# Layer-norm transposes evacuated from PSUM by the Scalar engine instead of the Vector engine, with the first max pieces started four pieces later

A Trainium2 kernel in raw Bass, reviewed for correctness before it was run.

## The reference

~~~python
import numpy as np
import jax
import jax.numpy as jnp
def _softmax(x, axis=-1):
    return jax.nn.softmax(x, axis=axis)
def _gelu(x):
    return jax.nn.gelu(x, approximate=True)
def _silu(x):
    return jax.nn.silu(x)
def _sigmoid(x):
    return jax.nn.sigmoid(x)
def _layernorm(x, axis=-1, eps=1e-05):
    m = jnp.mean(x, axis=axis, keepdims=True)
    v = jnp.var(x, axis=axis, keepdims=True)
    return (x - m) / jnp.sqrt(v + eps)
def _scatter_add(tgt, idx, src, axis=0):
    return tgt.at[idx].add(src)
def _segment_sum(src, seg, n):
    return jax.ops.segment_sum(src, seg, n)
kernel_name = 'mk_flamingo_gated_d1_seqx_r4_ca9f71'
def setup_inputs(seed: int=0):
    np.random.seed(seed)
    _w = jnp.asarray
    def _rec_inputs():
        import jax
        import jax.numpy as jnp
        _rk = jax.random.key(seed)
        x = -0.0002928 + 1 * jax.random.normal(jax.random.fold_in(_rk, 1), (4, 512, 256), jnp.float32)
        _lenS = 512 - jax.random.randint(jax.random.fold_in(_rk, 7), (4,), 0, max(1, 512 // 4) + 1, jnp.int32)
        _lenS2 = 1601 - jax.random.randint(jax.random.fold_in(_rk, 8), (4,), 0, max(1, 1601 // 4) + 1, jnp.int32)
        _ctx_512P = jax.random.normal(jax.random.fold_in(_rk, 11), (4, 16, 128), jnp.float32)
        _ctx_512c = jax.random.dirichlet(jax.random.fold_in(_rk, 511), 0.3 * jnp.ones((16,), jnp.float32), (4, 1601))
        _ctx_512t = jnp.einsum('bsk,bkd->bsd', _ctx_512c, _ctx_512P)
        _ctx_512t = _ctx_512t * jax.lax.rsqrt(jnp.mean(jnp.square(_ctx_512t)) + 1e-12) * 0.953939
        ctx_512 = 0.00222621 + 0.99962 * (_ctx_512t + 0.3 * jax.random.normal(jax.random.fold_in(_rk, 611), (4, 1601, 128), jnp.float32))
        _g = jax.random.normal(jax.random.fold_in(_rk, 9001), (2, 1), jnp.float32)
        _g = jnp.sign(_g) * jnp.maximum(jnp.abs(_g), 1.0) + (_g == 0) * 1.0
        g_xattn = _g[0]
        g_ffn = _g[1]
        return (x, ctx_512, g_xattn, g_ffn)
    x, ctx_512, g_xattn, g_ffn = _rec_inputs()
    def _L0_xattn_setup():
        import jax, jax.numpy as jnp
        import numpy as np
        B, T, TC, C, CC, H = (2, 512, 128, 256, 128, 16)
        D = C // H
        def _heads(t):
            b, l, _ = t.shape
            return t.reshape(b, l, H, D).transpose(0, 2, 1, 3)
        key = jax.random.key(seed)
        ks = jax.random.split(key, 18)
        w = lambda k, i, o: jax.random.normal(k, (i, o), jnp.float32) / np.sqrt(i).astype(np.float32)
        return {'x': jax.random.normal(ks[0], (B, T, C), jnp.float32), 'cross_input': jax.random.normal(ks[1], (B, TC, CC), jnp.float32), 'Wk': w(ks[2], C, C), 'bk': jnp.zeros((C,), jnp.float32), 'Wq': w(ks[3], C, C), 'bq': jnp.zeros((C,), jnp.float32), 'Wv': w(ks[4], C, C), 'bv': jnp.zeros((C,), jnp.float32), 'Wck': w(ks[5], CC, C), 'bck': jnp.zeros((C,), jnp.float32), 'Wcq': w(ks[6], C, C), 'bcq': jnp.zeros((C,), jnp.float32), 'Wcv': w(ks[7], CC, C), 'bcv': jnp.zeros((C,), jnp.float32), 'Wp': w(ks[8], C, C), 'bp': jnp.zeros((C,), jnp.float32)}
    _L0_xattn_all = _L0_xattn_setup()
    _L0_xattn_in = {k: v for k, v in _L0_xattn_all.items() if k in ('Wk', 'bk', 'Wq', 'bq', 'Wv', 'bv', 'Wck', 'bck', 'Wcq', 'bcq', 'Wcv', 'bcv', 'Wp', 'bp')}
    del _L0_xattn_all
    def _L0_ffn_setup():
        import jax, jax.numpy as jnp
        import numpy as np
        H, I, E_ROUTED, TOP_K = (256, 704, 7, 2)
        B, S = (4, 512)
        def _expert(h, g, u, d):
            return jnp.einsum('...i,hi->...h', jax.nn.silu(h @ g.T) * (h @ u.T), d)
        key = jax.random.key(seed)
        ks = jax.random.split(key, 10)
        sc = 0.02
        return {'x': jax.random.normal(ks[0], (B, S, H), dtype=jnp.float32), 'sg': jax.random.normal(ks[1], (I, H), dtype=jnp.float32) * sc, 'su': jax.random.normal(ks[2], (I, H), dtype=jnp.float32) * sc, 'sd': jax.random.normal(ks[3], (H, I), dtype=jnp.float32) * sc, 'rg': jax.random.normal(ks[4], (E_ROUTED, I, H), dtype=jnp.float32) * sc, 'ru': jax.random.normal(ks[5], (E_ROUTED, I, H), dtype=jnp.float32) * sc, 'rd': jax.random.normal(ks[6], (E_ROUTED, H, I), dtype=jnp.float32) * sc, 'wr': jax.random.normal(ks[7], (E_ROUTED, H), dtype=jnp.float32) * sc, 'rb': jnp.zeros((E_ROUTED,), dtype=jnp.float32)}
    _L0_ffn_all = _L0_ffn_setup()
    _L0_ffn_in = {k: v for k, v in _L0_ffn_all.items() if k in ('sg', 'su', 'sd', 'rg', 'ru', 'rd', 'wr', 'rb')}
    del _L0_ffn_all
    return {'x': x, 'ctx_512': ctx_512, 'g_xattn': g_xattn, 'g_ffn': g_ffn, 'L0_xattn_Wk': _L0_xattn_in['Wk'], 'L0_xattn_bk': _L0_xattn_in['bk'], 'L0_xattn_Wq': _L0_xattn_in['Wq'], 'L0_xattn_bq': _L0_xattn_in['bq'], 'L0_xattn_Wv': _L0_xattn_in['Wv'], 'L0_xattn_bv': _L0_xattn_in['bv'], 'L0_xattn_Wck': _L0_xattn_in['Wck'], 'L0_xattn_bck': _L0_xattn_in['bck'], 'L0_xattn_Wcq': _L0_xattn_in['Wcq'], 'L0_xattn_bcq': _L0_xattn_in['bcq'], 'L0_xattn_Wcv': _L0_xattn_in['Wcv'], 'L0_xattn_bcv': _L0_xattn_in['bcv'], 'L0_xattn_Wp': _L0_xattn_in['Wp'], 'L0_xattn_bp': _L0_xattn_in['bp'], 'L0_ffn_sg': _L0_ffn_in['sg'], 'L0_ffn_su': _L0_ffn_in['su'], 'L0_ffn_sd': _L0_ffn_in['sd'], 'L0_ffn_rg': _L0_ffn_in['rg'], 'L0_ffn_ru': _L0_ffn_in['ru'], 'L0_ffn_rd': _L0_ffn_in['rd'], 'L0_ffn_wr': _L0_ffn_in['wr'], 'L0_ffn_rb': _L0_ffn_in['rb']}
def reference(x, ctx_512, g_xattn, g_ffn, L0_xattn_Wk, L0_xattn_bk, L0_xattn_Wq, L0_xattn_bq, L0_xattn_Wv, L0_xattn_bv, L0_xattn_Wck, L0_xattn_bck, L0_xattn_Wcq, L0_xattn_bcq, L0_xattn_Wcv, L0_xattn_bcv, L0_xattn_Wp, L0_xattn_bp, L0_ffn_sg, L0_ffn_su, L0_ffn_sd, L0_ffn_rg, L0_ffn_ru, L0_ffn_rd, L0_ffn_wr, L0_ffn_rb):
    import jax
    import jax.numpy as jnp
    def _L0_xattn_ref(x, cross_input, Wk, bk, Wq, bq, Wv, bv, Wck, bck, Wcq, bcq, Wcv, bcv, Wp, bp):
        import jax, jax.numpy as jnp
        import numpy as np
        B, T, TC, C, CC, H = (2, 512, 128, 256, 128, 16)
        D = C // H
        def _heads(t):
            b, l, _ = t.shape
            return t.reshape(b, l, H, D).transpose(0, 2, 1, 3)
        scale = np.float32(1.0 / np.sqrt(D))
        q = _heads(x @ Wq + bq)
        k = _heads(x @ Wk + bk)
        v = _heads(x @ Wv + bv)
        att = jnp.einsum('bhqd,bhkd->bhqk', q, k) * scale
        causal = jnp.tril(jnp.ones((T, T), bool))
        att = jnp.where(causal[None, None], att, -jnp.inf)
        y = jnp.einsum('bhqk,bhkd->bhqd', jax.nn.softmax(att, axis=-1), v)
        qc = _heads(x @ Wcq + bcq)
        kc = _heads(cross_input @ Wck + bck)
        vc = _heads(cross_input @ Wcv + bcv)
        attc = jnp.einsum('bhqd,bhkd->bhqk', qc, kc) * scale
        y = y + jnp.einsum('bhqk,bhkd->bhqd', jax.nn.softmax(attc, axis=-1), vc)
        y = y.transpose(0, 2, 1, 3).reshape(x.shape[0], T, C)
        return y @ Wp + bp
    def _L0_ffn_ref(x, sg, su, sd, rg, ru, rd, wr, rb):
        import jax, jax.numpy as jnp
        import numpy as np
        H, I, E_ROUTED, TOP_K = (256, 704, 7, 2)
        B, S = (4, 512)
        def _expert(h, g, u, d):
            return jnp.einsum('...i,hi->...h', jax.nn.silu(h @ g.T) * (h @ u.T), d)
        shared_out = _expert(x, sg, su, sd)
        logits = x @ wr.T + rb
        probs = jax.nn.softmax(logits, axis=-1)
        scores, idx = jax.lax.top_k(probs, TOP_K)
        scores = scores / scores.sum(axis=-1, keepdims=True)
        w = jnp.sum(scores[..., None] * jax.nn.one_hot(idx, E_ROUTED, dtype=x.dtype), axis=-2)
        out = shared_out
        for e in range(E_ROUTED):
            out = out + w[..., e:e + 1] * _expert(x, rg[e], ru[e], rd[e])
        return out
    x = x + jnp.tanh(g_xattn[0]) * _L0_xattn_ref(_layernorm(x, axis=-1), ctx_512, L0_xattn_Wk, L0_xattn_bk, L0_xattn_Wq, L0_xattn_bq, L0_xattn_Wv, L0_xattn_bv, L0_xattn_Wck, L0_xattn_bck, L0_xattn_Wcq, L0_xattn_bcq, L0_xattn_Wcv, L0_xattn_bcv, L0_xattn_Wp, L0_xattn_bp)
    x = x + jnp.tanh(g_ffn[0]) * _L0_ffn_ref(_layernorm(x, axis=-1), L0_ffn_sg, L0_ffn_su, L0_ffn_sd, L0_ffn_rg, L0_ffn_ru, L0_ffn_rd, L0_ffn_wr, L0_ffn_rb)
    return x
_drawn_inputs = setup_inputs
def setup_inputs(seed=0):
    import zlib
    import numpy as np
    out = dict(_drawn_inputs(seed))
    spreads = {'L0_xattn_bk': (0.0, 2.0),
     'L0_xattn_bq': (0.0, 0.757),
     'L0_xattn_bv': (0.0, 0.1),
     'L0_xattn_bck': (0.0, 2.0),
     'L0_xattn_bcq': (0.0, 0.513),
     'L0_xattn_bcv': (0.0, 0.1),
     'L0_xattn_bp': (0.0, 0.1),
     'L0_ffn_rb': (0.0, 0.8)}
    factors = {'L0_ffn_rg': 3.334,
     'L0_ffn_ru': 3.29,
     'L0_ffn_rd': 3.293,
     'L0_ffn_wr': 4.006,
     'L0_ffn_sg': 2.79}
    for name, (base, spread) in spreads.items():
        noise = np.random.default_rng([zlib.crc32(name.encode()), seed]).standard_normal(out[name].shape)
        drawn = base * np.exp(spread * noise) if base else spread * noise
        out[name] = jnp.asarray(drawn.astype(out[name].dtype))
    for name, factor in factors.items():
        out[name] = (out[name] * factor).astype(out[name].dtype)
    return out
~~~

## The kernel before

This version passed the check below.

Parts that the change does not touch are left out, as marked.

~~~python
from contextlib import ExitStack
import numpy as np
import concourse.bass as bass
from concourse import mybir
F32 = mybir.dt.float32
BF16 = mybir.dt.bfloat16
U32 = mybir.dt.uint32
ACT = mybir.ActivationFunctionType
ALU = mybir.AluOpType
AX_X = mybir.AxisListType.X
P = 128
B, T, C = 4, 512, 256
TC, CC = 1601, 128
H, D = 16, 16
NB = 4
NS = NB + 2
NU = B * H
TT = T // P
NT = B * TT
CT = -(-TC // P)
CTAIL = TC - (CT - 1) * P
VT = TT + CT
NE, I = 7, 704
TOP = 2
E8 = NE + 1
CUTS = [(i, min(P, I - i)) for i in range(0, I, P)]
IT = len(CUTS)
WHOLE, REST = divmod(I, P)
SHARED_CUTS = [(i, min(P, I - i)) for i in range(0, I, P)]
assert len(SHARED_CUTS) == IT == WHOLE + 1 and 2 * REST == P
WE = 4 * I + IT * C
NTOK = B * T
NSLOT = (NTOK * TOP + NE * (P - 1)) // P
SHARED = NE
ROUTE_WIDTHS = [P, P, P, NT, E8 * E8, NSLOT, NSLOT + 1, NT, 1]
ROUTE_COLS = sum(ROUTE_WIDTHS)
ROUTE_AT = [(sum(ROUTE_WIDTHS[:i]), sum(ROUTE_WIDTHS[:i + 1])) for i in range(len(ROUTE_WIDTHS))]
SCALE = float(D) ** -0.5
EPS = 1e-5
LOW = -1e30
KROWS = 6 * D
MROWS = 2
VW = 32
CHUNK = 512
NCH = TC // CHUNK
TAIL = TC - NCH * CHUNK
CROSS_PIECES = [("cross", qt, j) for qt in range(TT) for j in range(NCH)]
MAX_PIECES = (CROSS_PIECES[0:1] + [("tail",), ("left", 1)] + CROSS_PIECES[1:4] + [("diag",)] + CROSS_PIECES[4:11]
              + [("left", 3)] + CROSS_PIECES[11:])
NMAX = len(MAX_PIECES)
NDVE = NMAX - 1
DIAG = MAX_PIECES.index(("diag",))
LEFT = {1: [(1, 0), (2, P)], 3: [(3, 0)]}
X, Y = True, False
GROUPS = [[(X, 0, 0), (X, 1, 512)], [(X, 2, 0), (Y, 0, 512)], [(X, 3, 0), (X, 4, 512)], [(X, 5, 0), (Y, 1, 512)],
          [(X, 6, 0), (X, 7, 512)], [(X, 8, 0), (X, 12, 512)], [(X, 9, 0), (X, 10, 512)],
          [(X, 11, 0), (Y, 2, 512), (Y, 3, 768)]]
BUFFER = [0, 1, 2, 3, 4, 5, 2, 3]
BUF_AT = [2048, 3072, 0, 1024, 4096, 5120]
BUF_END = 6144
NG = len(GROUPS)
PHASES = [[(X, 0), (X, 1), (X, 2), (Y, 0)], [(X, 3), (X, 4), (X, 5), (Y, 1)],
          [(X, 6), (X, 7), (X, 8), (X, 12)], [(X, 9), (X, 10), (X, 11), (Y, 2), (Y, 3)]]
NPH = len(PHASES)
EXPS_BY = [2, 4, 6, NG]
MASKS_BY = [1, 2, 2, TT]
MASKED = [(0, 1), (1, 3), (2, 7), (3, 7)]
WHERE = {(c, kt): BUF_AT[BUFFER[g]] + c0 for g, grp in enumerate(GROUPS) for c, kt, c0 in grp}
NR = 4
VR = 2
NQ = 5
CROSS, SELF, REST_SUMS = (0, 1, 2), 3, 4
CPAD = CT * P
KSIZE, QSIZE = (T + CPAD) // 2, T
BACK = 2
DONE = NMAX - BACK
MAXED = NMAX + DONE
NREDUCED = NU * NDVE - (MAXED - 2)
LN_SUMS_AT, LN_STD_AT, LN_ROWS_AT = [15, 20, 20, 20], [10, 15, 15, 15], [8, 11, 11, 11]
def numbered(order):
    out, maxes, scores = [], 0, 0
    for word in order.split():
        if word == "max":
            out.append(("max", maxes))
            maxes += 1
        elif word == "score":
# ... lines 87 to 90 left out
        else:
            out.append((word,))
    assert maxes == NMAX and scores == NG
    return out
PE_ORDER = numbered("max score max score max values3 "
                    "max score max score rows max max max values0 "
                    "max max score max score max max values1 "
                    "spare max score max score max rest values2")
FIRST_SCORES = [item for item in PE_ORDER if item[0] == "score" and item[1] < 2]
FIRST_ORDER = FIRST_SCORES + [item for item in PE_ORDER if item not in FIRST_SCORES]
ENTRIES = [item for item in PE_ORDER if item[0] in ("max", "spare", "rest")]
RING = 3
assert len(ENTRIES) % RING == 0
XN_BANK = [0, 1, 4, 5, 6, 7, 4, 5]
GH = P // D
NGRP = NU // GH
BEGUN = GH - 2
TURNS = NGRP - 1
DENS_IN, RECIP_IN, SUMS_IN, OUT_IN, RECIP_AT = 3, 4, 6, 7, 6
assert GH % NR == 0 and BEGUN >= 2
def group_of(u):
    done = u - BEGUN
    return divmod(done, GH) if 0 <= done < GH * TURNS else (None, None)
def run_steps(step):
    for u in range(NU):
        step(u, u % NR, u > 0, u + 1 < NU, u + 2 < NU, *group_of(u))
FIRST_AHEAD = 16
AHEAD = 10
WARM = 28
TURN_AHEAD = 4
PREP_CHUNKS = [(0, 401), (401, 801), (801, 1201), (1201, 1601)]
def width(cross, kt):
    return T if cross else T - kt * P
def program(nc, a):
    ctx = ExitStack()
    with ctx:
        def sb(name, shape, dt=F32):
            return ctx.enter_context(nc.sbuf_tensor(name, shape, dt))
        def sem(name):
            return ctx.enter_context(nc.semaphore(name))
        q_parts = nc.dram_tensor("q_parts", (NU, D, 3, 2 * T), BF16, kind="Internal").ap()
        k_parts = nc.dram_tensor("k_parts", (NU, D, 3, T + TC), BF16, kind="Internal").ap()
        o_parts = nc.dram_tensor("o_parts", (NU, NQ * VW, T), F32, kind="Internal").ap()
        recip_rows = nc.dram_tensor("recip_rows", (NGRP, 2, GH, T), F32, kind="Internal").ap()
        xn_rows = nc.dram_tensor("xn_rows", (NTOK, C), F32, kind="Internal").ap()
        ps = ctx.enter_context(nc.psum_tensor("ps", [P, 7, 512], F32))
        ps7 = ctx.enter_context(nc.psum_tensor("ps7", [P, 512], F32))
        x = sb("x", [P, NT, C])
        xnT = sb("xnT", [P, B, 2, T])
        yT = xnT[:, :, :, :].rearrange("p b k t -> p (b k) t")
        shared = sb("shared", [P, NT * C])
        xn = shared[:, :].rearrange("p (t c) -> p t c", t=NT)
        parts = [("values", NU * VT * D), ("big", B * TC), ("kst", (NR - 1) * KSIZE), ("qst", (NR - 1) * QSIZE),
                 ("vst", VR * VT * VW), ("wq", 6 * C), ("wck", C), ("wv", 2 * C), ("wcv", C), ("res", NB * 512)]
        place, end = {}, 0
        for part, n in parts:
            place[part] = (end, end + n)
            end += n
        arena = sb("arena", [P, max(end, (NE + 1) * WE)])
        def region(part):
            return arena[:, place[part][0]:place[part][1]]
# ... lines 152 to 194 left out
        DW = T // D
# ... lines 196 to 247 left out
        LEAD = NT // 2
        running = lanes[:, 4 * P:4 * P + 2 * (LEAD + NT) * E8].rearrange("p (b t e) -> p b t e", b=2, t=LEAD + NT)
        table = rt(NSLOT)
        empty = rt(NSLOT)
        result_at = rt(NSLOT)
        weights = arena[:, 0:(NE + 1) * WE].rearrange("p (e w) -> p e w", e=NE + 1)
        wgus = weights[:, SHARED, 0:4 * I].rearrange("p (k i) -> p k i", k=2)
        wds = weights[:, SHARED, 4 * I:WE].rearrange("p (i c) -> p i c", i=IT)
        LENT = 3
        hT = [h.rearrange("p (i t) -> p i t", i=IT) for h in (
            arena[:, LENT * WE:LENT * WE + IT * T], shared[:, 0:IT * T], work[:, :], shared[:, 0:IT * T])]
        HT_TILES = IT * T // C
        xg = wp
        yt = bv
        QUARTER, PIECE = P // 4, C // 4
        back = bv[:, 2, 0:NSLOT]
        row_at = bv[:, 2, NSLOT:2 * NSLOT].bitcast(U32)
        xgT = work[:, 0:4 * P].rearrange("p (b k t) -> p b k t", b=2, k=2)
        hidT = work[:, 4 * P:4 * P + 2 * WHOLE * P].rearrange("p (b i t) -> p b i t", b=2, i=WHOLE)
        hid_rest = work[:, WHOLE * T:WHOLE * T + 2 * P].rearrange("p (b t) -> p b t", b=2)
        gu_of = weights[:, :, 0:4 * I].rearrange("p e (j k i) -> p e j k i", j=2, k=2)
        HALF = WHOLE - 1
        gu = weights[:, SHARED, 0:4 * HALF * P].rearrange("p (j k i) -> p j k i", j=2, k=2)
        gu_last = weights[:, SHARED, 4 * HALF * P:4 * I].rearrange("p (k i) -> p k i", k=2)
        names = ("loaded first_load bias_load early late masks_load x_first seq1 seq2 seq3 setup_done ln_done std_ready sqrt_done prep_mm prep_freed hi_done mid_done "
                 "split_done scr0 scr1 scr2 scr3 scr4 scr5 stack0 stack1 stack2 stack3 v_ready qk_done exp_done pv_done max_mm max_red diag_in diag_masked diag_max mx_clear mcols_clear "
                 "m_all m_hi m_split rows_tr rows_evac rows_ready masked o_evac o_even o_odd rest_evac rest_even rest_odd parts_free den_in num_in den_half den_sum den_third num_half num_third num_sum recip_done recip_out recip_in y_cross y_self y_done dve_chain "
                 "pool_chain proj_mm xn_turned xn_freed x2_ready tanh_done bias_gated x_biased wr_ready logits_mm logits_out logits_turned gap_ready exp2_done "
                 "first_rows rows_out took_ready counts_mm counts_out lane_ready table_mm table_out "
                 "shared_load routed_load route_load up_mm silu_done h_done rest_zeros down_mm acc_done gathered0 gathered1 xT_ready "
                 "copied up2_mm silu2_done h2_done down2_mm y_ready scattered based routed rows_ready2").split()
        S = {n: sem(n) for n in names}
        scr = [S[f"scr{i}"] for i in range(NS)]
        stack = [S[f"stack{i}"] for i in range(NR)]
        sequence = [S["x_first"], S["seq1"], S["seq2"], S["seq3"]]
        gathered = [S["gathered0"], S["gathered1"]]
        o_written = [S["o_even"], S["o_odd"]]
        rest_written = [S["rest_even"], S["rest_odd"]]
        block = ctx.enter_context(nc.Block())
        def bank_of(*item):
            return (ps[:, 4, :], ps[:, 5, :], ps7[:, :])[ENTRIES.index(item) % RING]
        rows_bank = ps[:, 6, 0:P]
        NPROJ = 6
        def proj_bank(t):
            if t >= 2 * NPROJ:
                return (ps[:, 4, 0:C], ps[:, 5, 0:C], ps[:, 6, 0:C], ps7[:, 0:C])[t % TT]
            return (ps[:, 4, 0:C], ps[:, 5, 0:C], ps7[:, 0:C], ps[:, 2, 0:C], ps[:, 3, 0:C], ps[:, 6, 0:C])[t % NPROJ]
        def xn_bank(n):
            return ps7[:, :] if XN_BANK[n] == 7 else ps[:, XN_BANK[n], :]
# ... lines 297 to 325 left out
        for b in range(1, B):
            later_loads.append((*sequences(b, b + 1), sequence[b]))
            for c0, c1 in ((b * TC, b * TC + TC // 2), (b * TC + TC // 2, (b + 1) * TC)):
                later_loads.append((ctxT[:, c0:c1], a["ctxT"][:, c0:c1], sequence[b]))
            if b == 1:
                later_loads += [(*load, S["masks_load"]) for load in mask_loads]
            if b == B - 2:
                later_loads += [(*load, S["late"]) for load in late_loads]
        FIRST_LOADS, BIASES, EARLY, LOADED, MASKS, LATE = [16 * len(l) for l in (
            first_loads, bias_loads, early_loads, weight_loads, mask_loads, late_loads)]
        def mixed(some, others):
            return [p for _, p in sorted([((i + 0.5) / len(l), p) for l in (some, others) for i, p in enumerate(l)])]
        contexts = [mixed([("split", b, 3, hf, c0, c1) for hf in range(2) for c0, c1 in PREP_CHUNKS],
                          [("value", b, t) for t in range(TT, VT)]) for b in range(B)]
        own = [mixed([("split", b, t, hf, 0, T) for t in range(3) for hf in range(2)],
                     [("value", b, t) for t in range(TT)]) for b in range(B)]
        turns = [[("turn", b, k) for k in range(2)] for b in range(B)]
        sections = [contexts[0][:FIRST_AHEAD] + turns[0] + contexts[0][FIRST_AHEAD:FIRST_AHEAD + TURN_AHEAD]]
        for b in range(B):
            rest = contexts[b][FIRST_AHEAD + TURN_AHEAD if b == 0 else AHEAD:] + (contexts[b + 1][:AHEAD] if b < B - 1 else [])
            section = mixed(rest, own[b])
            if b < B - 1:
                section = section[:-TURN_AHEAD] + turns[b + 1] + section[-TURN_AHEAD:]
            sections.append(section)
        pieces = sections[0] + sections[1] + sections[2] + mixed(
            sections[3] + sections[4], [("max", c // NMAX, c % NMAX) for c in range(MAXED)])
        split_of = {}
        for n, p in enumerate(pieces):
            if p[0] == "split":
                split_of[n] = len(split_of)
        NSPLIT = len(split_of)
        NPREP = 7
        def prep_bank(n):
            return ps[:, (n - len(pieces)) % NPREP, :]
        def prep_clear(eng, bank):
            eng.wait_ge(S["prep_freed"], len(pieces) - NPREP + bank + 1)
        SWITCH = min(s for n, s in split_of.items() if n >= len(sections[0]) + len(sections[1]))
        LOAD_AFTER = [*range(5), *range(6, 6 + 2 * (len(later_loads) - 8), 2)]
        LOAD_AFTER += [max(SWITCH, LOAD_AFTER[-1]) + 6 + 2 * i for i in range(3)]
        def cut_slot(s):
            if s % NS < NB:
                return cut[:, s % NS, :, :]
            at = (0 if s >= SWITCH else B - 1) * TC + (s % NS - NB) * (3 * T // 2)
            return ctxT[:, at:at + 3 * T // 2].bitcast(BF16).rearrange("p (i t) -> p i t", i=3)
        def res_slot(s):
            if s % NS < NB:
                return res[:, s % NS, :]
            b = 0 if s >= SWITCH else B - 1
            return xnT[:, b, s % NS - NB, :]
        def uses(k, before):
            return len(range(k, before, NS))
        FIRST = 1 + max(s for n, s in split_of.items() if pieces[n][1] == 0)
        begin = [min(n for n, p in enumerate(pieces) if p[0] != "max" and p[1] == b) for b in range(B)]
        turn_end = {b: 1 + max(n for n, p in enumerate(pieces) if p[:2] == ("turn", b)) for b in range(B)}
        turn_at = [turn_end[b] - 2 for b in range(B)]
        ROWS_AT = pieces.index(("max", 0, NMAX - 1)) + 8
        REST_OF_FIRST = min(n for n, p in enumerate(pieces) if p[0] == "split" and p[4] >= first_cols
                            or p[0] == "value" and p[2] >= TT and (p[2] - TT + 1) * P > first_cols)
        SETUP = turn_end[1]
        BIAS_AT = []
# ... lines 386 to 396 left out
        def _(sp):
            for dst, src in first_loads:
                sp.dma_start(dst, src).then_inc(S["first_load"], 16)
            for dst, src in bias_loads:
                sp.dma_start(dst, src).then_inc(S["bias_load"], 16)
            for dst, src in early_loads:
                sp.dma_start(dst, src).then_inc(S["early"], 16)
            dst, src = sequences(0, 1)
            sp.dma_start(dst, src).then_inc(S["x_first"], 16)
            for dst, src in weight_loads:
                sp.dma_start(dst, src).then_inc(S["loaded"], 16)
            RUNS = ((0, 48), (48, 80), (80, 96))
            def stack_load(u, r, run, q):
# ... lines 410 to 423 left out
            for n, p in enumerate(pieces):
# ... lines 425 to 429 left out
                if i == 0:
                    for k in range(NS):
                        sp.wait_ge(scr[k], 16 * uses(k, FIRST))
                    sp.wait_ge(S["pool_chain"], 3 * NR)
                    sp.wait_ge(S["setup_done"], 1)
                if 0 <= i < len(first_stacks):
                    stack_load(*first_stacks[i])
                sp.wait_ge(S["split_done"], s + 1)
                sp.dma_start(scratch(b, t, hf, c0, c1), cut_slot(s)[:, :, 0:c1 - c0]).then_inc(scr[s % NS], 16)
                if s == LOAD_AFTER[-3]:
                    for k in range(NB, NS):
                        sp.wait_ge(scr[k], 16 * uses(k, SWITCH))
                if s in LOAD_AFTER:
                    dst, src, landed = later_loads[LOAD_AFTER.index(s)]
# ... lines 444 to 517 left out
            for b in range(B):
                sp.wait_ge(S["ln_done"], NT + TT * (b + 1))
                sp.dma_start(xn_rows[b * T:(b + 1) * T].rearrange("(t p) c -> p t c", p=P),
                             xn[:, b * TT:(b + 1) * TT, :]).then_inc(S["first_rows" if b < B - 1 else "rows_out"], 16)
# ... lines 522 to 544 left out
        def _(pe):
# ... lines 546 to 586 left out
            def max_piece(u, r, c):
                bank_free(u, "max", c)
                v, piece, slot = (u + 1, c + DONE, r + 1) if c < BACK else (u + 2, c - BACK, r + 2)
                max_product(v, slot % NR, piece, bank_of("max", c)).then_inc(S["max_mm"], 1)
            def max_rows(v, out):
                pe.wait_ge(S["m_split"], v + 1)
# ... lines 593 to 595 left out
            for _ in range(WARM):
                pe.matmul(ps7[:, 0:P], mcols[:, :], mcols[:, :], start=True, stop=True)
            pe.wait_ge(S["first_load"], FIRST_LOADS)
            for n, p in enumerate(pieces):
                bk = prep_bank(n)
                if n >= NPREP:
                    pe.wait_ge(S["prep_freed"], n - NPREP + 1)
                b = p[1]
                if n == REST_OF_FIRST:
                    pe.wait_ge(S["early"], EARLY)
                if n == ROWS_AT:
                    max_rows(0, ps7[:, 0:P])
                if b > 0 and n == begin[b]:
                    pe.wait_ge(sequence[b], 48)
                if p[0] == "max":
                    _, v, c = p
                    if v == 0 and c == 0:
                        pe.wait_ge(S["pool_chain"], 3 * NR)
                        pe.wait_ge(S["setup_done"], 1)
                    if c == 0:
                        pe.wait_ge(stack[v], 96)
                    mm = max_product(v, v, c, bk)
                elif p[0] == "turn":
                    if p[2] == 0:
                        pe.wait_ge(S["loaded"], LOADED)
                        pe.wait_ge(S["ln_done"], TT * (b + 1))
                    mm = layer_turn(bk, b, p[2])
                elif p[0] == "split":
                    _, _, t, hf, c0, c1 = p
                    if t < 3:
                        pe.wait_ge(S["prep_freed"], turn_end[b])
                        for k in range(2):
                            mm = pe.matmul(bk, wq[:, t, k, hf * P:(hf + 1) * P], xnT[:, b, k, :],
# ... lines 629 to 632 left out
                else:
# ... lines 634 to 638 left out
                    else:
                        k0 = (t - TT) * P
                        kn = min(P, TC - k0)
                        mm = pe.matmul(bk[0:kn, 0:C], ctxT[:, b * TC + k0:b * TC + k0 + kn], wcv[:, :],
                                       start=True, stop=True)
                mm.then_inc(S["prep_mm"], 1)
            def score(u, r, g, i):
                cross, kt, c0 = GROUPS[g][i]
# ... lines 647 to 727 left out
            def turn_logits():
# ... lines 729 to 731 left out
                mm.then_inc(S["logits_turned"], 1)
            pe.wait_ge(S["late"], LATE)
            pe.wait_ge(S["max_red"], NREDUCED)
            pe.wait_ge(S["rows_evac"], NU)
# ... lines 736 to 748 left out
            def turn_xn(b):
                pe.wait_ge(S["ln_done"], NT + TT * (b + 1))
                if b > 0:
                    pe.wait_ge(S["x2_ready"], NT)
# ... lines 753 to 824 left out
            def expert_of(i):
                return pe.value_load(tile_expert[0:1, bass.ds(i, 1)], min_val=0, max_val=NE - 1)
            def turn(i, b):
                up_main(i, b, 0)
                e = expert_of(i - 1)
# ... lines 830 to 885 left out
        def _(act):
            def deviations(k, b0, b1):
                act.wait_ge(S["std_ready"], k)
                act.activation(sd[:, b0 * TT:b1 * TT], sd[:, b0 * TT:b1 * TT], ACT.Sqrt).then_inc(S["sqrt_done"], 1)
            def first_part(n):
                _, b, t, hf, c0, c1 = pieces[n]
                s = split_of[n]
                act.wait_ge(S["prep_mm"], n + 1)
                if s >= NS:
                    act.wait_ge(scr[s % NS], 16 * (s // NS))
                act.activation(cut_slot(s)[:, place_of(t)[0], 0:c1 - c0], prep_bank(n)[:, 0:c1 - c0], ACT.Identity,
                               bias=bqk[:, t, hf:hf + 1]).then_inc(S["hi_done"], 1)
            def second_part(n):
                _, b, t, hf, c0, c1 = pieces[n]
                s = split_of[n]
                act.wait_ge(S["prep_freed"], n + 1)
                act.activation(cut_slot(s)[:, place_of(t)[1], 0:c1 - c0], res_slot(s)[:, 0:c1 - c0], ACT.Copy
                               ).then_inc(S["mid_done"], 1)
            def rows_out(v, out):
                act.wait_ge(S["rows_tr"], v + 1)
                if v:
                    act.wait_ge(S["rows_ready"], v * 16)
                act.activation(rowst[:, :], out[0:MROWS * 2 * TT, 0:P], ACT.Copy).then_inc(S["rows_evac"], 1)
            def rows_load(v, r):
                act.wait_ge(S["rows_evac"], v + 1)
                act.dma_start(qst[r][KROWS:KROWS + MROWS, :, :].rearrange("p i t -> p (i t)"), rowst[:, :]
                              ).then_inc(S["rows_ready"], 16)
            act.wait_ge(S["mcols_clear"], 1)
            act.activation(warm[:, :], mcols[:, 0:1], ACT.Sqrt)
            act.wait_ge(S["bias_load"], BIASES)
            splits = sorted(split_of)
            first_part(splits[0])
            for n, n_next in zip(splits, splits[1:]):
                first_part(n_next)
                second_part(n)
                if n < ROWS_AT <= n_next:
                    rows_out(0, ps7)
                    rows_load(0, 0)
                for b in range(B):
                    if n < turn_at[b] - LN_STD_AT[b] <= n_next:
                        deviations(1 + b, b, b + 1)
                        if b == B - 1:
                            act.activation(warm[:, :], gates[:, 0:1], ACT.Exp)
                if n < SETUP + 7 <= n_next:
                    act.wait_ge(S["masks_load"], MASKS)
                    act.activation(tg[:, :], gates[:, :], ACT.Tanh).then_inc(S["tanh_done"], 1)
            second_part(splits[-1])
            def diag_out(u):
                act.wait_ge(S["max_mm"], u * NMAX + (BACK + DIAG + 1))
                act.wait_ge(S["diag_max"], u + 2)
                act.activation(router[:, 0:T], bank_of("max", BACK + DIAG), ACT.Copy).then_inc(S["diag_in"], 1)
            def rest_out(u):
                act.wait_ge(S["pv_done"], u * NPH + 3)
                if u >= 2:
                    act.wait_ge(rest_written[u % 2], 16 * (u // 2))
                act.activation(restsb[u % 2][P - VW:P, :], bank_of("rest")[P - VW:P, :], ACT.Copy).then_inc(S["rest_evac"], 1)
            def sums_out(u):
                v = u - 1
                act.wait_ge(S["pv_done"], u * NPH)
                if v >= 2:
                    act.wait_ge(o_written[v % 2], 16 * (v // 2))
                act.activation(osb[v % 2], ps[:, 6, :], ACT.Copy).then_inc(S["o_evac"], 1)
            def step(u, r, prev, nxt, nxt2, group=None, h=None):
                for g in range(NG):
# ... lines 950 to 981 left out
            def xn_out(b):
                for n in (2 * b, 2 * b + 1):
                    act.wait_ge(S["xn_turned"], n + 1)
                    act.activation(xnT[:, b, n % 2, :], xn_bank(n), ACT.Copy).then_inc(S["xn_freed"], 1)
            def shared_silu(tb, it0=0, it1=IT):
                for it, (i0, m) in [*enumerate(SHARED_CUTS)][it0:it1]:
# ... lines 988 to 1011 left out
            act.wait_ge(S["logits_mm"], 1)
            act.activation(logit_rows, ps7[:, :], ACT.Copy).then_inc(S["logits_out"], 1)
            shared_silu(1, 2, IT)
            act.wait_ge(S["gap_ready"], 1)
# ... lines 1016 to 1022 left out
            act.activation(table, ps7[:, 0:NSLOT], ACT.Copy)
            act.activation(slot_weight[:, :], ps7[:, NSLOT:2 * NSLOT], ACT.Copy).then_inc(S["table_out"], 1)
            def expert_of(i):
                return act.value_load(tile_expert[0:1, bass.ds(i, 1)], min_val=0, max_val=NE - 1)
            def copy_main(e, j):
                act.activation(gu[:, j:j + 1, :, :], gu_of[:, bass.ds(e, 1), j, :, 0:HALF * P], ACT.Copy).then_inc(S["copied"], 1)
            def copy_last(e):
                w = HALF * P
                act.activation(gu_last[:, :, 0:P + REST].unsqueeze(1), gu_of[:, bass.ds(e, 1), 0, :, w:I], ACT.Copy)
                act.activation(gu_last[:, :, P + REST:2 * P].unsqueeze(1), gu_of[:, bass.ds(e, 1), 1, :, w + P:I], ACT.Copy)
                act.activation(gu_last[:, :, 2 * P:3 * P].unsqueeze(1), gu_of[:, bass.ds(e, 1), 1, :, w:w + P], ACT.Copy
                               ).then_inc(S["copied"], 1)
            def turn(i, b, ahead=True):
                if ahead:
                    e = expert_of(i + 1)
# ... lines 1038 to 1059 left out
        def _(pool):
# ... lines 1061 to 1084 left out
            for n, p in enumerate(pieces):
# ... lines 1086 to 1090 left out
                if s:
                    pool.wait_ge(S["split_done"], s)
                for v in range(2):
                    if n_before < pieces.index(("max", v, DIAG)) + 7 <= n:
                        diag_mask(v)
                n_before = n
                pool.wait_ge(S["mid_done"], s + 1)
                pool.tensor_tensor(cut_slot(s)[:, place_of(t)[2], 0:w], res_slot(s)[:, 0:w],
                                   cut_slot(s)[:, place_of(t)[1], 0:w], ALU.subtract).then_inc(S["split_done"], 1)
                if n in BIAS_AT:
                    tile = BIAS_AT.index(n)
                    pool.wait_ge(S["bias_gated"], 1)
                    pool.wait_ge(S["ln_done"], (tile // TT + 1) * TT)
                    pool.wait_ge(S["split_done"], s + 1)
                    pool.tensor_tensor(x[:, tile, :], x[:, tile, :], bv[:, 2, :], ALU.add).then_inc(S["x_biased"], 1)
                    pool.wait_ge(S["x_biased"], tile + 1)
# ... lines 1107 to 1127 left out
            def outputs(j):
# ... lines 1129 to 1135 left out
                pool.wait_ge(S["y_done"], j + 1)
                pool.nop(nofuse=True).then_inc(S["parts_free"], 1)
            def mask(u, n0, n1):
                for n in range(n0, n1):
# ... lines 1140 to 1161 left out
            for v in range(2):
                if n_before < pieces.index(("max", v, DIAG)) + 7:
                    diag_mask(v)
            pool.wait_ge(S["prep_freed"], len(pieces))
            value_copy(0, 0)
            pool.wait_ge(S["v_ready"], 1)
            fill_rows(NR - 1, 3 * NR)
            pool.nop(nofuse=True).then_inc(S["parts_free"], 1)
            run_steps(step)
            den_sums(NGRP - 1)
# ... lines 1172 to 1205 left out
        def _(dve):
# ... lines 1207 to 1215 left out
            def variances(t0, t1):
                for t in range(t0, t1 - 1):
                    dve.bn_aggr(mv[:, t, :], st[:, t, :])
                link(dve.bn_aggr(mv[:, t1 - 1, :], st[:, t1 - 1, :]))
                dve.tensor_scalar(sd[:, t0:t1], mv[:, t0:t1, 1], EPS, None, ALU.add).then_inc(S["std_ready"], 1)
            def scale_rows(t):
                dve.tensor_scalar(xn[:, t, :], x[:, t, :], mv[:, t, 0:1], rs[:, t:t + 1],
                                  ALU.subtract, ALU.mult).then_inc(S["ln_done"], 1)
            def reduce_bank(v, c, out):
                piece = MAX_PIECES[c]
# ... lines 1226 to 1235 left out
            def reduce_piece(u, c):
                dve.wait_ge(S["max_mm"], u * NMAX + (c + 1))
                v, piece = (u + 1, c + DONE) if c < BACK else (u + 2, c - BACK)
                reduce_bank(v, piece, bank_of("max", c)).then_inc(S["max_red"], 1)
            def diag_reduce(v):
                dve.wait_ge(S["diag_masked"], v + 1)
                if v:
                    dve.wait_ge(S["m_all"], v)
                dve.tensor_reduce(mx[:, 0, :, 2], diag, AX_X, ALU.max).then_inc(S["diag_max"], 1)
            def max_parts(v, i):
                if i == 0:
                    if v:
                        dve.wait_ge(S["max_red"], (v + 1) * NDVE - (MAXED - 2))
                        dve.wait_ge(S["m_split"], v)
                    dve.wait_ge(S["diag_max"], v + 1)
                    dve.tensor_reduce(mneg[:, :, :], mx[:, :, :, :], AX_X, ALU.max).then_inc(S["m_all"], 1)
                if i == 1:
                    dve.wait_ge(S["m_all"], v + 1)
                    dve.tensor_scalar(mparts[:, 0, :, :], mneg[:, :, :], -1.0, None, ALU.mult).then_inc(S["m_hi"], 1)
                if i == 2:
                    dve.wait_ge(S["m_hi"], v + 1)
                    dve.scalar_tensor_tensor(out=mparts[:, 1, :, :], in0=mneg[:, :, :], scalar=-1.0,
                                             in1=mparts[:, 0, :, :], op0=ALU.mult, op1=ALU.subtract
                                             ).then_inc(S["m_split"], 1)
            dve.wait_ge(S["bias_load"], BIASES)
            dve.wait_ge(S["pool_chain"], 1)
            dve.wait_ge(S["mcols_clear"], 1)
            dve.wait_ge(S["mx_clear"], 1)
            for n, p in enumerate(pieces):
                bk = prep_bank(n)
                b = p[1]
                for later in range(B):
# ... lines 1268 to 1274 left out
                    if ahead == LN_ROWS_AT[later]:
                        dve.wait_ge(S["sqrt_done"], 1 + later)
                        link(dve.reciprocal(rs[:, t0:t0 + TT], sd[:, t0:t0 + TT]))
                    if 0 <= LN_ROWS_AT[later] - ahead < TT:
                        scale_rows(t0 + LN_ROWS_AT[later] - ahead)
                if n == SETUP:
                    dve.wait_ge(S["loaded"], LOADED)
                    dve.wait_ge(S["masks_load"], MASKS)
                    dve.tensor_copy(identb[:, :], ident[:, :]).then_inc(S["setup_done"], 1)
                if n == SETUP + 12:
                    dve.wait_ge(S["tanh_done"], 1)
                    dve.tensor_scalar(bv[:, 2, :], bv[:, 2, :], tg[:, 0:1], None, ALU.mult).then_inc(S["bias_gated"], 1)
                dve.wait_ge(S["prep_mm"], n + 1)
                if p[0] == "max":
                    _, v, c = p
                    if (v, c) == (0, NMAX - 1):
                        diag_reduce(0)
                    if c == DIAG:
                        if v:
                            dve.wait_ge(S["diag_max"], v)
                        dve.tensor_copy(router[:, 0:T], bk).then_inc(S["diag_in"], 1)
                        dve.wait_ge(S["diag_in"], v + 1)
                        dve.nop().then_inc(S["prep_freed"], 1)
                    else:
                        reduce_bank(v, c, bk).then_inc(S["prep_freed"], 1)
                    if (v, c) == (0, NMAX - 1):
                        dve.wait_ge(S["prep_freed"], n + 1)
                        for i in range(3):
                            max_parts(0, i)
                elif p[0] == "turn":
                    if b == B - 1:
                        dve.wait_ge(S["split_done"], SWITCH)
                    dve.tensor_copy(xnT[:, b, p[2], :], bk).then_inc(S["prep_freed"], 1)
                elif p[0] == "split":
                    _, _, t, hf, c0, c1 = p
                    s = split_of[n]
                    dve.wait_ge(S["hi_done"], s + 1)
                    if s >= NS:
                        dve.wait_ge(S["split_done"], s - NS + 1)
                    dve.scalar_tensor_tensor(out=res_slot(s)[:, 0:c1 - c0], in0=bk[:, 0:c1 - c0],
                                             scalar=bqk[:, t, hf:hf + 1], in1=cut_slot(s)[:, place_of(t)[0], 0:c1 - c0],
                                             op0=ALU.add, op1=ALU.subtract).then_inc(S["prep_freed"], 1)
                else:
                    t = p[2]
                    kn = CTAIL if t == VT - 1 else P
                    dve.tensor_tensor(v_all[0:kn, b * H:(b + 1) * H, t, :],
                                      bk[0:kn, 0:C].rearrange("p (h d) -> p h d", h=H),
                                      bv[0:kn, 0 if t < TT else 1, :].rearrange("p (h d) -> p h d", h=H),
                                      ALU.add).then_inc(S["prep_freed"], 1)
            def reciprocals(j):
                dve.wait_ge(S["den_sum"], j + 1)
                dve.reciprocal(recip[:, :, :], den[:, 2:4, :]).then_inc(S["recip_done"], 1)
            def step(u, r, prev, nxt, nxt2, group=None, h=None):
                for c in range(NMAX):
                    if c == 0 and nxt:
                        diag_reduce(u + 1)
                    if c != BACK + DIAG and (nxt if c < BACK else nxt2):
# ... lines 1332 to 1338 left out
            def shared_hidden(tb, it0=0, it1=IT):
                for it, (i0, m) in [*enumerate(SHARED_CUTS)][it0:it1]:
# ... lines 1341 to 1344 left out
                    dve.tensor_tensor(h, h, up, ALU.mult).then_inc(S["h_done"], 1)
            dve.wait_ge(S["late"], LATE)
            link(dve.memset(wr_cols[:, :, :], 0.0))
            dve.tensor_copy(wr_cols[:, :, 0:NE], wr[:, :, :]).then_inc(S["wr_ready"], 1)
# ... lines 1349 to 1356 left out
            def tail_scale(t):
                if t % TT == 0:
                    dve.wait_ge(S["sqrt_done"], 1 + B + t // TT)
                    link(dve.reciprocal(rs[:, t:t + TT], sd[:, t:t + TT]))
                scale_rows(t)
# ... lines 1362 to 1394 left out
            link(dve.memset(lg[:, :, NE:E8], -3e38))
            dve.wait_ge(S["late"], LATE)
            dve.wait_ge(S["logits_turned"], 1)
            for b in range(B):
# ... lines 1399 to 1512 left out
            def result(i, b, first):
# ... lines 1514 to 1516 left out
                dve.tensor_scalar(yt[:, b, :], result_bank(b), slot_weight[:, bass.ds(i, 1)], None, ALU.mult
                                  ).then_inc(S["y_ready"], 1)
            def turn(i, b, first):
                rows_turned(i + 1, 1 - b)
                hidden(i, b)
# ... lines 1522 to 1550 left out
def kernel(**inputs):
# ... lines 1552 to 1592 left out
    aps = {k: nc.dram_tensor("in_" + k, v.shape, F32, kind="ExternalInput").ap() for k, v in arrays.items()}
    aps["out"] = nc.dram_tensor("out", (NTOK + P, C), F32, kind="ExternalOutput").ap()
# ... lines 1595 to 1598 left out
~~~

## The change

During preparation the Vector engine is the busy engine, so the change hands the PSUM-to-SBUF copy of each transposed layer-norm half to the Scalar engine. `turned_out` does that copy and raises `turn_out`. The Vector engine only waits for that semaphore and passes the bank on through `prep_freed`, so the other users of `prep_freed` keep their counts. `MAX_AHEAD = 4` puts four ordinary pieces before the first max piece, which gives the stacks of the first units more time to arrive.

~~~diff
--- before.py
+++ after.py
@@ -115,8 +115,9 @@
     for u in range(NU):
         step(u, u % NR, u > 0, u + 1 < NU, u + 2 < NU, *group_of(u))
 FIRST_AHEAD = 16
 AHEAD = 10
+MAX_AHEAD = 4
 WARM = 28
 TURN_AHEAD = 4
 PREP_CHUNKS = [(0, 401), (401, 801), (801, 1201), (1201, 1601)]
 def width(cross, kt):
@@ -268,9 +269,9 @@
         gu_of = weights[:, :, 0:4 * I].rearrange("p e (j k i) -> p e j k i", j=2, k=2)
         HALF = WHOLE - 1
         gu = weights[:, SHARED, 0:4 * HALF * P].rearrange("p (j k i) -> p j k i", j=2, k=2)
         gu_last = weights[:, SHARED, 4 * HALF * P:4 * I].rearrange("p (k i) -> p k i", k=2)
-        names = ("loaded first_load bias_load early late masks_load x_first seq1 seq2 seq3 setup_done ln_done std_ready sqrt_done prep_mm prep_freed hi_done mid_done "
+        names = ("turn_out loaded first_load bias_load early late masks_load x_first seq1 seq2 seq3 setup_done ln_done std_ready sqrt_done prep_mm prep_freed hi_done mid_done "
                  "split_done scr0 scr1 scr2 scr3 scr4 scr5 stack0 stack1 stack2 stack3 v_ready qk_done exp_done pv_done max_mm max_red diag_in diag_masked diag_max mx_clear mcols_clear "
                  "m_all m_hi m_split rows_tr rows_evac rows_ready masked o_evac o_even o_odd rest_evac rest_even rest_odd parts_free den_in num_in den_half den_sum den_third num_half num_third num_sum recip_done recip_out recip_in y_cross y_self y_done dve_chain "
                  "pool_chain proj_mm xn_turned xn_freed x2_ready tanh_done bias_gated x_biased wr_ready logits_mm logits_out logits_turned gap_ready exp2_done "
                  "first_rows rows_out took_ready counts_mm counts_out lane_ready table_mm table_out "
@@ -346,10 +347,11 @@
             section = mixed(rest, own[b])
             if b < B - 1:
                 section = section[:-TURN_AHEAD] + turns[b + 1] + section[-TURN_AHEAD:]
             sections.append(section)
-        pieces = sections[0] + sections[1] + sections[2] + mixed(
-            sections[3] + sections[4], [("max", c // NMAX, c % NMAX) for c in range(MAXED)])
+        last = sections[3] + sections[4]
+        pieces = sections[0] + sections[1] + sections[2] + last[:MAX_AHEAD] + mixed(
+            last[MAX_AHEAD:], [("max", c // NMAX, c % NMAX) for c in range(MAXED)])
         split_of = {}
         for n, p in enumerate(pieces):
             if p[0] == "split":
                 split_of[n] = len(split_of)
@@ -912,11 +914,20 @@
                               ).then_inc(S["rows_ready"], 16)
             act.wait_ge(S["mcols_clear"], 1)
             act.activation(warm[:, :], mcols[:, 0:1], ACT.Sqrt)
             act.wait_ge(S["bias_load"], BIASES)
+            def turned_out(n):
+                _, b, k = pieces[n]
+                act.wait_ge(S["prep_mm"], n + 1)
+                if b == B - 1:
+                    act.wait_ge(S["split_done"], SWITCH)
+                act.activation(xnT[:, b, k, :], prep_bank(n), ACT.Copy).then_inc(S["turn_out"], 1)
             splits = sorted(split_of)
             first_part(splits[0])
             for n, n_next in zip(splits, splits[1:]):
+                for m in range(n + 1, n_next):
+                    if pieces[m][0] == "turn":
+                        turned_out(m)
                 first_part(n_next)
                 second_part(n)
                 if n < ROWS_AT <= n_next:
                     rows_out(0, ps7)
@@ -1301,11 +1312,10 @@
                         dve.wait_ge(S["prep_freed"], n + 1)
                         for i in range(3):
                             max_parts(0, i)
                 elif p[0] == "turn":
-                    if b == B - 1:
-                        dve.wait_ge(S["split_done"], SWITCH)
-                    dve.tensor_copy(xnT[:, b, p[2], :], bk).then_inc(S["prep_freed"], 1)
+                    dve.wait_ge(S["turn_out"], 2 * b + p[2] + 1)
+                    dve.nop().then_inc(S["prep_freed"], 1)
                 elif p[0] == "split":
                     _, _, t, hf, c0, c1 = p
                     s = split_of[n]
                     dve.wait_ge(S["hi_done"], s + 1)
~~~

## The check

The check is the build for the chip, then a run in the instruction-level simulator with its race detector on. The run must end, and the outputs must be finite and agree with the reference within bounds. The ways it can end:

A. it passes
B. a data race: two accesses to the same memory (SBUF, PSUM or DRAM) that nothing orders, a PSUM bank conflict among them
C. a semaphore race: a wait that different increments can meet, or an increment or clear that is not ordered with a wait and can change what the wait sees
D. deadlock or hang: instructions wait on each other for ever, whether the build finds the cycle, the simulator stops, or the run times out
E. NaN or inf turns up in an output or on the way
F. wrong values: finite, but they differ from the reference by more than the check allows
G. a read of memory that was never written or still holds another tile's data, or an access out of bounds
H. the build refuses the kernel: no space, an operand or instruction that the hardware rules do not allow, or a check of the builder such as low-precision accumulation
I. the chip stops the program with an error

## The review, before the run

**Coverage and counts.** The turns are pieces 16/17, 39/40, 72/73 and one pair in the mixed tail. Each lies between two consecutive splits, so `for m in range(n + 1, n_next)` visits all eight in order. `turn_out` reaches 8, and the waits `2 * b + p[2] + 1` are 1 to 8. Safe.

**xnT.** The writer is now ACT. PE reads it after `prep_freed >= turn_end[b]`, which includes the DVE nops that waited for `turn_out`. For b=3 the slot doubled as `res_slot` before SWITCH. `act.wait_ge(S["split_done"], SWITCH)` moved along with the copy and covers Pool's last read. Later residual writes into `xnT[:, 0]` follow `prep_mm` of later pieces. Safe.

**Turn bank.** ACT reads it after `prep_mm >= n + 1`. PE reuses it seven pieces later, behind the nop. Shapes are the same [128, 512] fp32, and the copy does no arithmetic. Safe if the count means what it says.

**Deadlock.** ACT now runs the turns before `second_part(n)`.
- The old code already ran `first_part(n_next)` there, which waits for a later PE piece.
- For b=3, let the last split before the pair be q. Then come max 13, a value, turn 0 (q+3), max 14, turn 1 (q+5), and the next split at q+10.
- PE at q+10 needs `prep_freed >= q + 4`. That needs split q, whose `hi_done` is already issued, and turn 0, which ACT has already copied. No cycle.
- The square root for b=3 falls at the split 15 pieces before `turn_at`, and DVE needs it 11 before. Fine.

**MAX_AHEAD.**
- Working through 50 other pieces against 30 max pieces, no max piece has fewer ordinary pieces ahead of it than before, so the stacks are not needed earlier.
- Ties in `mixed` compare different strings, so the sort holds.
- `diag_mask(0)` falls on a split 13 pieces before max 15, where `diag_reduce(0)` waits for it.
- `ROWS_AT` is eight pieces after max 15 and well inside the list.
- The body of `BIAS_AT` is not shown; the splits after the last turn are enough for its tiles.

**Least trusted: who increments `prep_freed`, and in what order.** The new lines are `dve.wait_ge(S["turn_out"], 2 * b + p[2] + 1)` and `dve.nop().then_inc(S["prep_freed"], 1)`. The Trainium skill's page on PSUM says a nop runs on the sequencer, which waits only for earlier instructions to be dispatched, so its increment is no completion signal.

Piece 38 is a value. Its DVE `tensor_tensor` raises `prep_freed` on completion. Piece 39 is a turn. Its `turn_out` depends on ACT and on PE's piece 39, which needs only `prep_freed >= 33`. Nothing in that chain includes the completion of DVE's piece 38.

The nop may therefore fire while piece 38 is still reading its bank. `prep_freed` can reach 39 from pieces 0–37 plus the nop. PE's wait for 39, before piece 45 overwrites that bank, can then be met by either increment.

The same happens at 15→16 and 72. In the tail it happens at the value before turn 0, and at max 14, whose reduction sits between the two turns.

The older nop on this semaphore does not have this hole. It follows `dve.wait_ge(S["diag_in"], v + 1)`, a wait on DVE's own copy, which orders every earlier DVE completion. The old turn used `tensor_copy(...).then_inc(S["prep_freed"], 1)`, an engine completion in order. No line in the new branch replaces that. It passes only if the detector treats a nop as completing in order with the engine's work.

NaN, layout and build limits: no new exposure; one more semaphore fits in the 256 on the core, of which some are reserved.

A 38%, B 8%, C 43%, D 5%, E 1%, F 2%, G 1%, H 1%, I 1%

Forecast: C

## The result

The version failed with a semaphore race.

~~~text
SemaphoreRace: DVE (I-17765) increments semaphore 116:prep_freed from 16 to 17 and is not ordered after PE (I-1258)'s wait for it >= 13, which can be met by DVE (I-17755) (incremented it to 13) and also by this update: on hardware the wait may pass after either.
~~~

## The repair

A later version passed the same check. Against the failing version:

~~~diff
--- before.py
+++ after.py
@@ -1308,18 +1308,19 @@
                         dve.nop().then_inc(S["prep_freed"], 1)
                     else:
                         reduce_bank(v, c, bk).then_inc(S["prep_freed"], 1)
                     if (v, c) == (0, NMAX - 1):
                         dve.wait_ge(S["prep_freed"], n + 1)
                         for i in range(3):
                             max_parts(0, i)
                 elif p[0] == "turn":
                     dve.wait_ge(S["turn_out"], 2 * b + p[2] + 1)
+                    dve.wait_ge(S["prep_freed"], n)
                     dve.nop().then_inc(S["prep_freed"], 1)
                 elif p[0] == "split":
                     _, _, t, hf, c0, c1 = p
                     s = split_of[n]
                     dve.wait_ge(S["hi_done"], s + 1)
                     if s >= NS:
                         dve.wait_ge(S["split_done"], s - NS + 1)
                     dve.scalar_tensor_tensor(out=res_slot(s)[:, 0:c1 - c0], in0=bk[:, 0:c1 - c0],
                                              scalar=bqk[:, t, hf:hf + 1], in1=cut_slot(s)[:, place_of(t)[0], 0:c1 - c0],
~~~

## Why

**The fault.** It lies in the new turn branch on the Vector engine: `dve.wait_ge(S["turn_out"], 2 * b + p[2] + 1)` followed by `dve.nop().then_inc(S["prep_freed"], 1)`. The old branch raised `prep_freed` from a `tensor_copy`, which finishes in the engine's order, after the pieces before it. A nop runs on the sequencer, and nothing in the new branch makes it wait for all of those pieces.

**Deriving the numbers.** `contexts[0]` mixes 8 splits and 13 values. Its first 16 entries put splits at pieces 1, 3, 6, 9, 11 and 14 and values elsewhere, including 12, 13 and 15. Pieces 16 and 17 are the first turns, and the next split is piece 19. Every piece raises `prep_freed` once, so the increment "from 16 to 17" is the nop of piece 16. PE's "wait for it >= 13" is `pe.wait_ge(S["prep_freed"], n - NPREP + 1)` at n = 19, because 19 - 7 + 1 = 13. It guards the bank of piece 12, which piece 19 reuses. The increment to 13 is piece 12's `tensor_tensor`.

**What is ordered before that nop.**
- `turn_out` >= 1 comes from ACT's copy of piece 16.
- Earlier in ACT's program, the loop trip for splits 11 and 14 ran `second_part(11)`, which waits for `prep_freed` >= 12. So pieces 0 to 11 have finished.
- PE's own wait before piece 16 gives only 10.
- The next wait of ACT on `prep_freed`, in `second_part(14)`, comes after both turn copies.

Pieces 12 to 15 are therefore issued ahead of the nop but not known to be complete. With 12 increments landed, the nop alone makes 13. PE could then start piece 19 while piece 12 is still being read from that bank. This is the ambiguity the tool states: the wait "can be met by" piece 12's increment "and also by this update".

**The repair.** `dve.wait_ge(S["prep_freed"], n)` before the nop is the whole cure. The n earlier pieces give exactly n increments, so the wait holds the nop until all of them are done, the previous turn's nop included. The nop can then only be increment n + 1. The wait concerns increments of earlier DVE instructions only, so it adds no cycle. It supplies a missing ordering and does not merely quiet the checker. The diagonal branch already does the equivalent with `dve.wait_ge(S["diag_in"], v + 1)`, a wait on the engine's own copy.

**What is unrelated.** `MAX_AHEAD` and the `last` split change only the mix built from `sections[3] + sections[4]`, long after piece 16. `turned_out` and its waits stay unchanged in the passing version.

**Not settled.** The message reports one pair. That the other turns had the same hole follows from the code and was not reported by a run. Whether the early passage would occur in real time is not shown.

## On a chip

By the Trainium skill's PSUM page a nop's increment can fire while earlier engine instructions are still in flight, so the hazard is real on a chip: PE could overwrite a bank that the Vector engine is still reading, which gives wrong data or a PSUM collision error. No run shows whether the actual timing reaches that overlap; for the reported pair the nop would have to come before piece 12 finishes, although ACT still has work to do after piece 11.

## The review in hindsight

The review chose the right letter for the right reason. The deciding step was asking what orders the new nop after earlier DVE work, and comparing it with the older nop behind `diag_in`: "No line in the new branch replaces that."

Its one real shortfall is reach. It considered only the piece directly before each turn ("The same happens at 15→16 and 72"). The reported wait is for 13, so the nop could overtake four pieces, 12 to 15. Following ACT's program back to `second_part(11)` and its wait for `prep_freed` >= 12 would have given the exact number before any run.

It also left 38% on a pass, on the possibility that a nop might be treated as completing in order. The PSUM page it had cited speaks against that for the chip, though it says nothing of the detector.

## What to carry to other kernels

When work moves to another engine and a nop is left behind to keep a semaphore count going, check that the nop waits for the completion of everything earlier that raises the same semaphore. The replaced engine instruction gave that order for free; a wait on the other engine's semaphore gives only what that engine itself had waited for. To find the lowest wait that can become ambiguous, count the increments proven complete before the nop and add one.
